# Expert feed-forward, causal attention and a second expert feed-forward with layer norms

A Trainium2 kernel in raw Bass, and a series of changes to it. Each change is traced through the code, then its result is given.

The kernel handles 4096 tokens in three phases: a top-2 expert layer that also forms queries, keys and values, causal attention over 16 groups of four heads, and a projection followed by the expert layer again. Each engine has one instruction queue, written by `sync`, `gpsimd`, `scalar`, `tensor` and `vector`, and semaphore counts order the queues against each other; `at(events)` adds `CREDIT` to a count and takes a negative integer count as zero. The expert phases go through eight chunks of 512 tokens, with transposed activations split into a high and a low part in `xt`. In attention the tensor engine issues the score units of 12 key blocks per group, ScalarE takes their exponentials, Pool masks the diagonal blocks, and `products` follows some blocks behind as `PRODUCTS` sets out. During the last two groups, `lead` callbacks named by `(early, block)` put the start of the second expert phase between the attention steps; an `early` of 0 is the last group.

## The inputs

The reference program's inputs, by name, type and shape:

~~~text
L0_attn_target: float32 [4, 1024, 256]
L0_attn_w_qkv: float32 [256, 768]
L0_attn_w_proj: float32 [256, 256]
L0_attn_b_proj: float32 [256]
L0_attn_ln_gamma: float32 [256]
L0_attn_ln_beta: float32 [256]
L0_ffn_w_router: float32 [8, 256]
L0_ffn_b_router: float32 [8]
L0_ffn_w_experts: float32 [8, 256, 256]
L0_ffn_b_experts: float32 [8, 256]
~~~

## The kernel

This version passes the check below. Parts that the changes do not touch are left out, as marked.

~~~python
from contextlib import ExitStack
import concourse.bass as bass
import numpy as np
from concourse import mybir
F32 = mybir.dt.float32
F32R = mybir.dt.float32r
BF16 = mybir.dt.bfloat16
ALU = mybir.AluOpType
ACT = mybir.ActivationFunctionType
AX = mybir.AxisListType
ds = bass.ds
P = 128
BATCH, SEQ, D = 4, 1024, 256
TOK = BATCH * SEQ
NT = TOK // P
DK = D // P
NE = 8
HEADS, HD = 16, 16
CH = 512
TPC = CH // P
NCH = TOK // CH
EPS = 1e-5
GH = 4
HGS = HEADS // GH
NG = BATCH * HGS
KT = SEQ // P
SLOT = 32
SCALE = HD ** -0.5
MASKED = -1.0e30
ROWS = 6 * HD
MROWS = ROWS + 3
PARTS = ((0, 3), (3, 2), (5, 1))
EPIECES = NE * D // CH
WBANKS = 1 + EPIECES * DK
FIRST = (16, 23, 34, 35)
CREDIT = 8
INVERT_AT = 30
MAXIMA = (3, 3, 2, 3, 5, 4, 4, 3, 4, 3, 4, 1)
MAXIMUM_FIRST = (1, 1, 1, 1, 0, 0, 1, 1, 1, 0, 0, 1)
BEHIND = -2
PRODUCTS = ((0, 0), (1, 2), (3, 1), (6, 1), (8, 2), (8, 1), (0, 0), (7, 2), (8, 1), (0, 0), (2, 1), (0, 1))
def at(events):
    return max(events, 0) + CREDIT if isinstance(events, int) else events + CREDIT
class Group:
    def __init__(self, turn, u):
        self.turn, self.u = turn, u
        self.n = 3 * turn + u
    def __add__(self, k):
# ... lines 49 to 53 left out
def build(nc, x, w_qkv, w_proj, b_proj, ln_gamma, ln_beta, w_router, b_router, w_experts, b_experts, out):
# ... lines 55 to 57 left out
    s.q_parts = nc.dram_tensor("q_parts", (3, D, TOK), BF16).ap()
    s.k_parts = nc.dram_tensor("k_parts", (3, D, TOK), BF16).ap()
    s.att_num = nc.dram_tensor("att_num", (D, TOK), F32).ap()
    s.att_rec = nc.dram_tensor("att_rec", (HEADS, TOK), F32).ap()
# ... lines 62 to 68 left out
    with ExitStack() as ctx:
        def sb(name, shape, dt=F32, scope=ctx):
            return scope.enter_context(nc.sbuf_tensor(name, shape, dt))
# ... lines 72 to 88 left out
        s.banks = [ctx.enter_context(nc.psum_tensor(f"bank{n}", [P, CH], F32)) for n in range(8)]
# ... lines 90 to 115 left out
def ffn(nc, s, ctx, a, first):
    tag = "a" if first else "c"
    offset = s.behind_v if first else s.v_at
    def sb(name, shape, dt=F32):
        nonlocal offset
        here, size = offset, int(np.prod(shape[1:])) * (2 if dt == BF16 else 4)
        offset += -(-size // 32) * 32
        return nc.alloc_sbuf_tensor_at(f"{tag}_{name}", shape, dt, offset=here)
    every = []
    def sem(name):
        every.append(ctx.enter_context(nc.semaphore(f"{tag}_{name}")))
        return every[-1]
    q = Signals()
    if first:
        def once(name):
            return ctx.enter_context(nc.semaphore(name))
# ... lines 132 to 146 left out
    if first:
        q.st2, q.aggr2, q.std2, q.rstd2, q.norm2 = sem("st2"), sem("aggr2"), sem("std2"), sem("rstd2"), sem("norm2")
        q.xh2_ready, q.turned2, q.hi2_ready, q.lo2_ready = sem("xh2_ready"), sem("turned2"), sem("hi2_ready"), sem("lo2_ready")
        q.v_bank, q.v_ready, q.qk_bank = sem("v_bank"), sem("v_ready"), sem("qk_bank")
        q.qk_hi, q.qk_rest, q.qk_mid, q.qk_lo = sem("qk_hi"), sem("qk_rest"), sem("qk_mid"), sem("qk_lo")
        q.stored = s.qk_stored = [sem(f"stored{j}") for j in range(4)]
    else:
        q.num_loaded0, q.num_loaded1, q.att_ready = sem("num_loaded0"), sem("num_loaded1"), sem("att_ready")
        q.proj_bank, q.resid_ready, q.resid_bias, q.xa_ready = sem("proj_bank"), sem("resid_ready"), sem("resid_bias"), sem("xa_ready")
        q.st3, q.aggr3, q.std3, q.rstd3, q.norm3 = sem("st3"), sem("aggr3"), sem("std3"), sem("rstd3"), sem("norm3")
        q.y_ready, q.scaled, q.x_shifted, q.x2_ready = sem("y_ready"), sem("scaled"), sem("x_shifted"), sem("x2_ready")
        q.written = sem("written")
    if first:
        xt = [[sb(f"xt{par}{n}", [P, DK, CH], F32R) for n in range(2)] for par in range(2)]
        s.wqk = [sb(f"wqk{n}", [P, DK, 2 * D], F32R) for n in range(2)]
        s.wv = [sb(f"wv{n}", [P, DK, D], F32R) for n in range(2)]
    else:
        num = [sb(f"num{par}", [P, DK, CH]) for par in range(2)]
        rec = [sb(f"rec{par}", [P, DK, CH]) for par in range(2)]
        att = [sb(f"att{par}", [P, DK, CH]) for par in range(2)]
        resid = sb("resid", [P, TPC, D])
# ... lines 168 to 211 left out
    def slots(engine, slot):
        slot(0, 0, 0)
        with engine.Fori(0, pairs) as i:
            for u in range(1, 3):
                slot(2 * i + u, u % 2, i + u // 2)
        for c in range(1 + 2 * pairs, last_slot + 1):
            slot(c, c % 2, c // 2)
    def takes_first(c, n):
        return first and isinstance(c, int) and c == NCH - 1 and n < FIRST[0] // TPC
    def exists(c):
        return not isinstance(c, int) or 0 <= c < NCH
    def tiles(c):
        return ds(TPC * c, TPC)
# ... lines 225 to 248 left out
    def xs_tile(m):
        return lambda t: s.xs[:, row(m, t), :].rearrange("p a d -> p (a d)")
# ... lines 251 to 264 left out
    def ring_wait(pe, c, i):
        if i >= 4:
            pe.wait_ge(q.combined, at(32 * c + 2 * (i - 3) if exists(c) else 32 * NCH))
            if not exists(c):
                pe.wait_ge(q.qk_rest, at(4 * (c - 2) + (i - 16) + 1))
# ... lines 270 to 273 left out
    def sync(sp):
# ... lines 275 to 304 left out
        def store_parts(m):
            for j in range(4):
                dst = (s.q_parts, s.k_parts)[j // 2]
                sp.wait_ge(q.qk_lo, at(4 * m + j + 1))
                sp.dma_start(dst[:, (j % 2) * P:(j % 2 + 1) * P, ds(CH * m, CH)].rearrange("a p n -> p a n"),
                             part[j][:]).then_inc(q.stored[j], 16)
        def slot(c, par, nth):
            if first:
                if isinstance(c, int) and c == NCH:
                    sp.wait_ge(q.ffn_bank, at(16 * NCH))
                    a.load(sp, Group(0, 1))
                if isinstance(c, int) and c == NCH - 2:
                    for j in range(4):
                        sp.wait_ge(q.stored[j], at(16 * (SEQ // CH)))
                    a.load(sp, Group(0, 0))
                if exists(c - 1):
                    store_parts(c - 1)
            else:
                if exists(c + 3):
                    load_attention(c + 3, 1 - par)
                sp.wait_ge(q.x_ready, at(TPC * c + TPC))
                sp.dma_start(s.out[:, tiles(c), :], s.xs[:, tiles(c), :]).then_inc(q.written, 16)
        if not first:
            def lead(early, block):
# ... lines 329 to 341 left out
        else:
            sp.wait_ge(q.written, at(16 * NCH))
    def gpsimd(pool):
        if first:
            pool.memset(s.ident[:], 0.0).then_inc(q.consts, 1)
            pool.memset(s.before[:], 1.0).then_inc(q.consts, 1)
            pool.memset(s.eps[:], EPS).then_inc(q.consts, 1)
            pool.wait_ge(q.consts, 3)
            pool.affine_select(out=s.ident[:], in_=s.ident[:], compare_op=ALU.not_equal, fill=1.0, base=0,
                               pattern=[[-1, P]], channel_multiplier=1).then_inc(q.consts, 1)
            pool.memset(s.bias_rows[:], 0.0).then_inc(q.bias_zero, 1)
            before = s.before[:].rearrange("p (t e) f -> p t e f", e=NE)
            pool.affine_select(out=before, in_=before, compare_op=ALU.is_gt, fill=0.0, base=0,
                               pattern=[[0, TPC], [1, NE], [-1, NE]], channel_multiplier=0).then_inc(q.consts, 1)
        def clear_masks():
            for par in range(2):
# ... lines 358 to 364 left out
        def low_parts(m):
            for j in range(4):
                pool.wait_ge(q.qk_mid, at(4 * m + j + 1))
                pool.tensor_tensor(part[j][:, 2, :], rest[j % 2][:], part[j][:, 1, :],
                                   ALU.subtract).then_inc(q.qk_lo, 1)
        def add_bias(m):
            pool.wait_ge(q.resid_ready, at(m + 1))
            pool.wait_ge(q.xa_ready, at(2 * m))
            wide = s.bproj[:].unsqueeze(1).broadcast_to([P, TPC, D])
            pool.tensor_tensor(residb[:], resid[:], wide, ALU.add).then_inc(q.resid_bias, 1)
        def shift_x(m):
            pool.wait_ge(q.x2_ready, at(m))
            pool.sem_inc(q.apart, 1)
            pool.tensor_tensor(xb[:], s.xs[:, tiles(m), :], s.beta[:].unsqueeze(1).broadcast_to([P, TPC, D]),
                               ALU.add).then_inc(q.x_shifted, 1)
# ... lines 380 to 382 left out
                               ALU.mult).then_inc(q.scaled, 1)
            pool.wait_ge(q.scaled, at(m + 1))
            pool.wait_ge(q.x_shifted, at(m + 1))
            pool.sem_inc(q.apart, 1)
            pool.tensor_tensor(s.xs[:, tiles(m), :], yg[:], xb[:], ALU.add).then_inc(q.x2_ready, 1)
        def slot(c, par, nth):
            if first:
                if exists(c):
                    add_tiles(c, range(TPC))
                if isinstance(c, int) and c == NCH:
                    pool.wait_ge(q.qk_lo, at(4 * (NCH - 1)))
                    pool.wait_ge(q.ffn_bank, at(16 * NCH))
                    a.ones_keys(pool, 1, 3)
                    pool.wait_ge(q.v_bank, at(2 * NCH))
                    a.ones_keys(pool, 2, 4)
                    a.ones_values(pool, 1, 5)
                if exists(c - 1):
                    low_parts(c - 1)
                if isinstance(c, int) and c == NCH - 2:
                    a.ready_group0(pool)
            else:
                if exists(c + 2):
                    affine_add(c + 2)
                add_tiles(c, (0, 1))
                if exists(c + 3):
                    add_bias(c + 3)
                    shift_x(c + 3)
                add_tiles(c, (2, 3))
        if first:
            clear_masks()
        else:
            def lead(early, block):
                if (early, block) == (0, 1):
                    clear_masks()
                if (early, block) == (1, 4):
                    pool.wait_ge(a.expd, at(a.nexp * (NG - 2)))
                    shift_x(0)
                    add_bias(0)
                if (early, block) == (0, 3):
                    add_bias(1)
                if (early, block) == (0, 4):
                    shift_x(1)
            a.gpsimd(pool, lead)
            add_bias(2)
            shift_x(2)
        slots(pool, slot)
        if first:
            pool.wait_ge(q.qk_bank, at(4 * NCH))
    def scalar(act):
        def weights_hi(banks):
# ... lines 433 to 440 left out
        def split_hi(m, par):
            act.wait_ge(q.turned, at(m + 1))
            act.wait_ge(q.ffn_bank, at(16 * (m - 1)))
            for h in range(DK):
                act.activation(xt[par][0][:, h, :], pt[h][:], ACT.Copy).then_inc(q.hi_ready, 1)
        def logits_out(m):
            act.wait_ge(q.router_done, at(m + 1))
            act.wait_ge(q.logits_turned, at(m))
            act.activation(logits_t[:], pr[0:NE, :], ACT.Identity, bias=s.brouter[:, 0:1]).then_inc(q.logits_ready, 1)
        def mask_out(m, par):
            act.wait_ge(q.mask_turned, at(m + 1))
            act.wait_ge(q.bias_done, at(2 * (m - 1)))
            act.activation(mask_t[par][:], pr_b[:], ACT.Copy).then_inc(q.maskt_ready, 1)
        def bias_out(c, pair):
            act.wait_ge(q.bias_done, at(2 * c + pair + 1))
            act.wait_ge(q.combined, at(8 * (TPC * (c - 1) + 2 * pair + 2)))
            act.activation(ybias[pair][:].rearrange("p t d -> p (t d)"), pb[:], ACT.Copy).then_inc(q.bias_ready, 1)
        def spread(m):
            act.wait_ge(q.xh_ready, at(m))
            inverse_std(act, m, mv, std, ln, q.normed_aggr, q.std_done, q.rstd_done)
        def norm(m):
            act.wait_ge(q.norm_ready, at(m + 1))
            act.wait_ge(q.turned, at(m))
            act.sem_inc(q.apart, 1)
            normalize(act, xh, xs_tile(m), lambda t, n: ln[:, t, n:n + 1], q.xh_ready)
# ... lines 466 to 471 left out
        def split2(m):
            act.wait_ge(q.turned2, at(m + 1))
            act.wait_ge(q.v_bank, at(2 * m))
            act.wait_ge(q.qk_bank, at(4 * m))
            act.wait_ge(q.lo2_ready, at(m))
# ... lines 477 to 479 left out
        def v_out(m):
            for pair in range(2):
                act.wait_ge(q.v_bank, at(2 * m + pair + 1))
                act.sem_inc(q.apart, 1)
                act.activation(s.v_all[:, ds(TPC * m + 2 * pair, 2), :], pt[pair][:].rearrange("p (t d) -> p t d", d=D),
# ... lines 485 to 492 left out
        def residual(m):
            act.wait_ge(q.resid_bias, at(m))
            act.sem_inc(q.apart, 1)
            normalize(act, resid, xs_tile(m), ln2_of(m), q.resid_ready)
        def spread3(m):
            act.wait_ge(q.y_ready, at(m))
            inverse_std(act, m, mv3, std3, ln3, q.aggr3, q.std3, q.rstd3)
        def norm3(m):
# ... lines 501 to 503 left out
            normalize(act, yn, lambda t: xa[:, t, :], lambda t, n: ln3[:, t, n:n + 1], q.y_ready)
        def slot(c, par, nth):
            if exists(c):
                bias_out(c, 0)
            if first and exists(c - 1):
                norm2(c - 1)
            if not first and exists(c + 2):
                norm3(c + 2)
            if exists(c + 1):
                split_hi(c + 1, 1 - par)
                logits_out(c + 1)
            if exists(c):
                bias_out(c, 1)
            if first and exists(c - 1):
                split2(c - 1)
            if not first and exists(c + 3):
                residual(c + 3)
            if exists(c + 2):
                spread(c + 2)
            if exists(c + 1):
                mask_out(c + 1, 1 - par)
            if exists(c + 2):
                norm(c + 2)
            if first and exists(c - 1):
                v_out(c - 1)
                for j in (0, 2):
                    qk_hi(c - 1, j)
                    qk_hi(c - 1, j + 1)
                    qk_mid(c - 1, j)
                    qk_mid(c - 1, j + 1)
        if first:
# ... lines 535 to 539 left out
            act.dma_start(wv_in, s.w_v).then_inc(q.v_in, 16)
            act.wait_ge(q.consts, 3)
            act.activation(unused[:], s.eps[:, 0:1], ACT.Exp)
            weights_hi((0,))
# ... lines 544 to 554 left out
            act.activation(s.wv[0][:], wv_in, ACT.Copy).then_inc(q.wqk_hi, 1)
            mask_out(0, 0)
            spread(1)
            norm(1)
        else:
            def lead(early, block):
                if (early, block) == (1, 6):
                    act.wait_ge(a.v_copied, at(NG))
                    residual(0)
                if (early, block) == (0, 2):
                    residual(1)
                if (early, block) == (0, 1):
                    spread3(0)
                if (early, block) == (0, 4):
                    spread(0)
                    spread3(1)
                if (early, block) == (0, 7):
                    split_hi(0, 0)
                if (early, block) == (0, 9):
                    logits_out(0)
            a.scalar(act, lead)
            mask_out(0, 0)
            spread(1)
            norm(1)
        slots(act, slot)
        if first:
            for j in range(4):
                act.wait_ge(q.stored[j], at(16 * NCH))
    def tensor(pe):
        def turn(m):
            pe.wait_ge(q.xh_ready, at(m + 1))
            if first:
                pe.wait_ge(q.v_ready, at(2 * (m - 2)))
            elif isinstance(m, int):
                pe.wait_ge(q.xa_ready, at(2 * min(m + 2, NCH)))
            else:
                pe.wait_ge(q.xa_ready, at(2 * (m + 2)))
            pe.wait_ge(q.lo_ready, at(2 * m))
            transpose_chunk(pt, xh).then_inc(q.turned, 1)
        def router(m, par):
            pe.wait_ge(q.lo_ready, at(2 * m + 2))
            pe.wait_ge(q.maskt_ready, at(m))
            pair_product(pr[0:NE, :], s.wr, slice(0, NE), xt[par], slice(0, CH), True).then_inc(q.router_done, 1)
# ... lines 598 to 615 left out
        def experts(c, par, t, which=range(4)):
            for n in which:
                ring_wait(pe, c, 4 * t + n)
                pair_product(ring[n][:], s.we, slice(n * CH, (n + 1) * CH), xt[par], slice(t * P, (t + 1) * P),
                             False).then_inc(q.ffn_bank, 1)
                if (t, n) == (TPC - 1, 2) and exists(c + 1):
                    turn_mask(c + 1, 1 - par)
                if takes_first(c, n):
                    if (t, n) == (0, 0):
                        pe.wait_ge(a.consts, at(2))
                        pe.wait_ge(q.maskt_ready, at(NCH))
                    a.first_scores(pe, FIRST[0] // TPC * t + n, FIRST[0] // TPC * t + n + 1)
        def turn2(m):
            pe.wait_ge(q.xh2_ready, at(m + 1))
            pe.wait_ge(q.lo_ready, at(2 * min(m + 3, NCH) if isinstance(m, int) else 2 * (m + 3)))
            pe.wait_ge(q.v_ready, at(2 * m))
            transpose_chunk(pt, xh2).then_inc(q.turned2, 1)
        def values(m):
            pe.wait_ge(q.lo2_ready, at(m + 1))
            for pair in range(2):
                for i in range(2):
                    t = 2 * pair + i
                    last = pair_product(pt[pair][:, i * D:(i + 1) * D], s.wv, slice(0, D), xt2r, slice(t * P, (t + 1) * P),
                                        False)
                last.then_inc(q.v_bank, 1)
        def queries_keys(m, c):
            pe.wait_ge(q.lo2_ready, at(m + 1))
            for j in range(4):
                ring_wait(pe, c, 16 + j)
                pair_product(ring[j][:], s.wqk, slice(j * P, (j + 1) * P), xt2r, slice(0, CH),
                             True).then_inc(q.qk_bank, 1)
        def project(m, par, pairs=(0, 1)):
            pe.wait_ge(q.att_ready, at(m + 1))
            pe.wait_ge(q.lo_ready, at(2 * (m - 1) if not isinstance(m, int) or m > 1 else 0))
            pe.wait_ge(q.xa_ready, at(2 * m))
            for pair in pairs:
                for i in range(2):
                    for h in range(DK):
                        t = 2 * pair + i
                        last = nc.tensor.matmul(pt[pair][:, i * D:(i + 1) * D], att[par][:, h, t * P:(t + 1) * P],
                                                s.wp[:, h, :], start=(h == 0), stop=(h == DK - 1))
                last.then_inc(q.proj_bank, 1)
        def slot(c, par, nth):
            if not first and exists(c + 2):
                project(c + 2, par)
            if first and isinstance(c, int) and c == 0:
                experts(0, 0, 0, (0, 1))
                turn_mask(0, 0)
                experts(0, 0, 0, (2,))
                pe.wait_ge(q.bias_placed, 16 * 3 * TPC)
                bias(0, 0, 0)
                experts(0, 0, 0, (3,))
                pe.wait_ge(q.wqk_lo, 2)
# ... lines 669 to 677 left out
            if first and not exists(c):
                pe.wait_ge(q.bias_ready, at(2 * NCH))
                pe.wait_ge(q.qk_rest, at(4 * (NCH - 1)))
                a.first_scores(pe, FIRST[0], FIRST[1])
            if first and exists(c - 1):
# ... lines 683 to 714 left out
        if first:
            pe.wait_ge(q.consts, 4)
            turn_weights(range(5))
            turn(0)
# ... lines 719 to 721 left out
            turn_logits(0)
            pe.wait_ge(q.w_lo, WBANKS)
        else:
            def lead(early, block):
                if (early, block) == (1, 10):
                    pe.wait_ge(a.mread, at(a.max_banks))
                    project(0, 0, (0,))
                if (early, block) == (1, 11):
                    project(0, 0, (1,))
                if (early, block) == (0, 2):
                    project(1, 1, (0,))
                    project(1, 1, (1,))
                if (early, block) == (0, 7):
                    turn(0)
                if (early, block) == (0, 9):
                    router(0, 0)
                if (early, block) == (0, 10):
                    turn_logits(0)
            a.tensor(pe, lead)
            turn_mask(0, 0)
            pe.wait_ge(a.expd, at(a.nexp * NG))
            pe.wait_ge(a.o_copied, at(2 * NG))
        slots(pe, slot)
        if first:
            pe.wait_ge(q.v_ready, at(2 * NCH))
            pe.wait_ge(q.qk_rest, at(4 * NCH))
    def vector(dve):
        def weights_lo(banks):
            for k in banks:
# ... lines 751 to 759 left out
        def bias_parts():
# ... lines 761 to 767 left out
            dve.tensor_tensor(be_part[:, 2, :], be_rest[:], be_part[:, 1, :], ALU.subtract).then_inc(q.bias_step, 1)
        def norm(m):
            if first and isinstance(m, int) and m <= 2:
                dve.wait_ge(q.x_in[m], 16)
                dve.sem_inc(q.apart, 1)
            if not first:
                dve.wait_ge(q.x2_ready, at(m + 1))
                dve.sem_inc(q.apart, 1)
            norm_stats(dve, xs_tile(m), m, st, mv, q.normed_stats, q.normed_aggr)
        def scale(m):
            norm_scale(dve, m, mv, ln, q.rstd_done, q.norm_ready)
        def norm2(m):
# ... lines 780 to 782 left out
            norm_scale(dve, m, mv2, s.ln2[:, tiles(m), :], q.rstd2, q.norm2)
        def split_lo(m, par):
            for h in range(DK):
                dve.wait_ge(q.hi_ready, at(2 * m + h + 1))
                dve.tensor_tensor(xt[par][1][:, h, :], pt[h][:], xt[par][0][:, h, :].bitcast(F32),
                                  ALU.subtract).then_inc(q.lo_ready, 1)
# ... lines 789 to 794 left out
        def ranks(m, par):
            dve.wait_ge(q.logits_turned, at(m + 1))
            dve.tensor_copy(logits[:], pr[:, 0:TPC * NE]).then_inc(q.logits_copied, 1)
            dve.wait_ge(q.logits_copied, at(m + 1))
            other = logits[:].rearrange("p (t e) -> p t e", e=NE).unsqueeze(2).broadcast_to([P, TPC, NE, NE])
            own = logits[:].unsqueeze(2).broadcast_to([P, TPC * NE, NE])
            wide = lambda a: a[:].rearrange("p (t e) f -> p t e f", e=NE)
            own4 = own.rearrange("p (t e) f -> p t e f", e=NE)
            dve.tensor_tensor(wide(eq), other, own4, ALU.is_equal).then_inc(q.rank_step, 1)
            dve.tensor_tensor(wide(gt), other, own4, ALU.is_gt).then_inc(q.rank_step, 1)
            dve.wait_ge(q.rank_step, at(5 * m + 1))
            dve.tensor_tensor(wins[:], eq[:], s.before[:], ALU.mult).then_inc(q.rank_step, 1)
            dve.wait_ge(q.rank_step, at(5 * m + 3))
            dve.tensor_tensor(eq[:], wins[:], gt[:], ALU.add).then_inc(q.rank_step, 1)
            dve.wait_ge(q.rank_step, at(5 * m + 4))
            dve.tensor_reduce(rank[:], eq[:], AX.X, ALU.add).then_inc(q.rank_step, 1)
            dve.wait_ge(q.rank_step, at(5 * m + 5))
            dve.wait_ge(q.mask_zero, at(2))
            dve.wait_ge(q.mask_turned, at(m - 1))
            copies = rank[:].rearrange("p (t e) -> p t e", e=NE).unsqueeze(2).broadcast_to([P, TPC, 3, NE])
            dve.tensor_scalar(mask[par][:, :, 0:3 * NE].rearrange("p t (a e) -> p t a e", e=NE), copies,
                              2.0, 0.5, ALU.is_lt, ALU.mult).then_inc(q.mask_ready, 1)
        def combine(c, par, t):
            done = 8 * (TPC * c + t)
            for n in range(4):
                dve.wait_ge(q.ffn_bank, at(16 * c + 4 * t + n + 1))
                if n == 0:
                    dve.wait_ge(q.bias_ready, at(2 * c + t // 2 + 1))
# ... lines 823 to 836 left out
        def qk_rests(m):
            for j in range(4):
                dve.wait_ge(q.qk_hi, at(4 * m + j + 1))
                dve.wait_ge(q.qk_lo, at(4 * m + j - 1))
                dve.tensor_tensor(rest[j % 2][:], ring[j][:], part[j][:, 0, :], ALU.subtract).then_inc(q.qk_rest, 1)
        def attended(m, par, nth):
            dve.wait_ge((q.num_loaded0, q.num_loaded1)[par], at(16 * 3 * (nth + 1)))
            dve.wait_ge(q.proj_bank, at(2 * (m - 1)))
            dve.tensor_tensor(att[par][:], num[par][:], rec[par][:], ALU.mult).then_inc(q.att_ready, 1)
        def add_residual(m):
            dve.wait_ge(q.resid_bias, at(m + 1))
            dve.wait_ge(q.y_ready, at(m))
            for pair in range(2):
                dve.wait_ge(q.proj_bank, at(2 * m + pair + 1))
                dve.tensor_tensor(xa[:, 2 * pair:2 * pair + 2, :], pt[pair][:].rearrange("p (t d) -> p t d", d=D),
                                  residb[:, 2 * pair:2 * pair + 2, :], ALU.add).then_inc(q.xa_ready, 1)
            dve.wait_ge(q.xa_ready, at(2 * m + 2))
            norm_stats(dve, lambda t: xa[:, t, :], m, st3, mv3, q.st3, q.aggr3)
        def scale3(m):
            norm_scale(dve, m, mv3, ln3, q.rstd3, q.norm3)
        def slot(c, par, nth):
            if first and exists(c - 1):
                norm2(c - 1)
            if first and not exists(c):
                a.first_reads(dve, FIRST[0], FIRST[1])
            if not first and exists(c + 2):
                add_residual(c + 2)
                scale3(c + 2)
            if exists(c):
                combine(c, par, 0)
            if exists(c + 1):
                split_lo(c + 1, 1 - par)
            if exists(c):
                combine(c, par, 1)
            if not first and exists(c + 3):
                attended(c + 3, 1 - par, nth + 1 + par)
            if exists(c):
                combine(c, par, 2)
            if exists(c + 1):
                ranks(c + 1, 1 - par)
            if first and exists(c - 1):
                split2(c - 1)
            if first and not exists(c):
                a.first_reads(dve, FIRST[1], FIRST[3])
            if exists(c + 2):
                norm(c + 2)
                scale(c + 2)
            if exists(c):
                combine(c, par, 3)
            if first and exists(c - 1):
                qk_rests(c - 1)
        if first:
            norm(0)
            bias_parts()
            scale(0)
            dve.wait_ge(q.consts, 5)
            dve.sem_inc(q.apart, 1)
            dve.tensor_copy(s.ident_b[:], s.ident[:]).then_inc(q.consts, 1)
            weights_lo(range(5))
            split_lo(0, 0)
# ... lines 897 to 904 left out
        else:
            def scale_tiles(dst, src, ln_, done):
                for t in range(TPC):
                    last = dve.tensor_scalar(dst[:, t, :], src(t), ln_[:, t, 0:1], ln_[:, t, 1:2], ALU.mult, ALU.add)
                last.then_inc(done, 1)
            def sublayer(m):
                dve.wait_ge(q.norm3, at(m + 1))
                dve.wait_ge(q.x2_ready, at(m))
                dve.sem_inc(q.apart, 1)
                scale_tiles(yn, lambda t: xa[:, t, :], ln3, q.y_ready)
                dve.wait_ge(q.y_ready, at(m + 1))
                dve.tensor_tensor(yg[:], yn[:], s.gamma[:].unsqueeze(1).broadcast_to([P, TPC, D]),
                                  ALU.mult).then_inc(q.scaled, 1)
                dve.wait_ge(q.scaled, at(m + 1))
                dve.wait_ge(q.x_shifted, at(m + 1))
                dve.sem_inc(q.apart, 1)
                dve.tensor_tensor(s.xs[:, tiles(m), :], yg[:], xb[:], ALU.add).then_inc(q.x2_ready, 1)
            def lead(early, block):
                if (early, block) == (1, 24):
                    dve.wait_ge(a.v_copied, at(NG))
                    attended(0, 0, 0)
                    attended(1, 1, 0)
                if (early, block) == (0, 0):
                    add_residual(0)
                    scale3(0)
                    sublayer(0)
                    norm(0)
                    add_residual(1)
                    scale(0)
                    dve.wait_ge(q.norm_ready, at(1))
                    scale_tiles(xh, xs_tile(0), ln, q.xh_ready)
                    scale3(1)
                    sublayer(1)
                    split_lo(0, 0)
                    attended(2, 0, 1)
                    dve.wait_ge(q.resid_bias, at(2))
                    dve.sem_inc(q.apart, 1)
                    scale_tiles(resid, xs_tile(2), s.ln2[:, tiles(2), :], q.resid_ready)
                if (early, block) == (0, 2):
                    ranks(0, 0)
                    norm(1)
                    scale(1)
            a.vector(dve, lead)
        slots(dve, slot)
    f = Signals()
    f.every = every
    f.sync, f.gpsimd, f.scalar, f.tensor, f.vector = sync, gpsimd, scalar, tensor, vector
    return f
def query_blocks():
    for i in range(KT):
        for lo in range(0, (i + 1) * P, CH):
            width = min(CH, (i + 1) * P - lo)
            yield i, lo, width, CH // width, lo + width == (i + 1) * P
def key_blocks():
# ... lines 959 to 962 left out
def max_units():
    return [(i, lo, width, range(c, c + hp), diagonal) for i, lo, width, hp, diagonal in query_blocks()
            for c in range(0, GH, hp)]
def paced(exps, maxima, maximum_first):
    steps, done = [], 0
    for n in range(exps):
# ... lines 969 to 974 left out
def attention(nc, s, ctx):
# ... lines 976 to 992 left out
    def sem(name):
        every.append(ctx.enter_context(nc.semaphore(f"b_{name}")))
        return every[-1]
# ... lines 996 to 1028 left out
    def slots(slot):
        for g in range(NG):
            slot(Group(0, 0) + g)
    def exists(g):
        return not isinstance(g.n, int) or 0 <= g.n < NG
# ... lines 1034 to 1049 left out
    def load(sp, g):
        sp.wait_ge(escore, at(nexp * (g.n - 2)))
        head, tok = (g.n % HGS) * (GH * HD), (g.n // HGS) * SEQ
        for part, (piece, reps) in enumerate(PARTS):
            q_src = s.q_parts[part, ds(head, GH * HD), ds(tok, SEQ)].rearrange("(c r) n -> r c n", r=HD)
            for a in range(reps):
                sp.dma_start(qs[g.u][piece + a:ROWS:6, :, :], q_src).then_inc(loaded[g.u], 16)
                k_src = s.k_parts[a, ds(head, GH * HD), ds(tok, SEQ)].rearrange("(c r) n -> r c n", r=HD)
                sp.dma_start(ks[g.u][piece + a:ROWS:6, :, :], k_src).then_inc(loaded[g.u], 16)
    def copy_values(pool, g):
        src = s.v_all[:, ds((g.n // HGS) * KT, KT), ds((g.n % HGS) * (GH * HD), GH * HD)]
        pool.tensor_copy(vs[g.n % 2][:, :, :, 0:HD], src.rearrange("p j (c r) -> p j c r", r=HD)).then_inc(v_copied, 1)
    def ones_values(pool, u, nth):
        pool.memset(vs[u][:, :, :, HD:SLOT], 1.0).then_inc(vones, 1)
        pool.wait_ge(vones, at(nth))
    def ones_keys(pool, u, nth):
        pool.memset(ks[u][ROWS:MROWS, :, :], 1.0).then_inc(vones, 1)
        pool.wait_ge(vones, at(nth))
    def ready_group0(pool):
        pool.memset(below[:], 0.0).then_inc(consts, 1)
        pool.wait_ge(consts, at(1))
        pool.affine_select(out=masked_b[:], in_=masked_b[:], compare_op=ALU.is_ge, fill=MASKED, base=0,
                           pattern=[[-1, P]], channel_multiplier=1).then_inc(consts, 1)
        pool.wait_ge(consts, at(2))
        ones_values(pool, 0, 1)
        ones_keys(pool, 0, 2)
        copy_values(pool, Group(0, 0))
    def max_scores(pe, entry, position, bank):
        g, n = entry
        pe.wait_ge(mread, at(position - 2))
        if n is None:
            pe.wait_ge(mfinal, at(g.n + 1))
            nc.tensor.transpose(ms[bank][0:GH * KT, 0:P], neg1[g.u][:].rearrange("p c i -> p (c i)"),
                                s.ident[:]).then_inc(mscore, 1)
            return
# ... lines 1085 to 1091 left out
    def max_read(dve, entry, position, bank):
# ... lines 1093 to 1120 left out
        if n == len(munits) - 1:
            dve.wait_ge(mread, at(position + 1))
            late = neg1[g.u][:, :, CH // P:KT]
            dve.tensor_tensor(late, late, neg2[g.u][:], ALU.min).then_inc(mfinal, 1)
    def first_bank(position):
        return 0 if position < FIRST[0] else position % 3
# ... lines 1127 to 1134 left out
    def sync(sp, lead):
# ... lines 1136 to 1140 left out
        def store(g):
            head, tok = (g.n % HGS) * (GH * HD), (g.n // HGS) * SEQ
            sp.wait_ge(o_copied, at(2 * g.n + 2))
            for c in range(GH):
                sp.dma_start(s.att_num[ds(head + c * HD, HD), ds(tok, SEQ)],
                             oev[g.n % 2][SLOT * c:SLOT * c + HD, :]).then_inc(stored[g.u], 16)
                sp.dma_start(den[g.u][SLOT * c:SLOT * (c + 1), :],
                             oev[g.n % 2][SLOT * c + HD:SLOT * c + HD + 1, :]).then_inc(den_placed[g.u], 16)
        def store_inverse(g):
            tok = (g.n // HGS) * SEQ
            sp.wait_ge(inverted, at(g.n + 1))
            for c in range(GH):
                dst = s.att_rec[ds((g.n % HGS) * GH + c, 1), ds(tok, SEQ)].rearrange("a (p n) -> (a p) n", p=SLOT)
                sp.dma_start(dst, rcp[g.u][SLOT * c:SLOT * (c + 1), :]).then_inc(rec_stored[g.u], 16)
        place_maxima(Group(0, 0))
        for one in s.qk_stored:
            sp.wait_ge(one, at(16 * NCH))
        def slot(g):
            if exists(g + 2):
                load(sp, g + 2)
            lead_step(lead, g, -1)
            if exists(g + (-1)):
                store(g + (-1))
            lead_step(lead, g, 0)
            if exists(g + 1):
                place_maxima(g + 1)
            if exists(g + (-1)):
                store_inverse(g + (-1))
        slots(slot)
        store(Group(0, 0) + (NG - 1))
        store_inverse(Group(0, 0) + (NG - 1))
        for u in range(3):
            sp.wait_ge(stored[u], at(16 * GH * len(range(u, NG, 3))))
            sp.wait_ge(rec_stored[u], at(16 * GH * len(range(u, NG, 3))))
    def gpsimd(pool, lead):
        def slot(g):
            for b, (j, half, start, width) in enumerate(keys):
                if b in sel_blocks:
                    pool.wait_ge(expd, at(nexp * g.n + unit0[b + 1]))
                    pool.sem_inc(apart, 1)
                    part = probs[b % 4][:, :, 0:P]
                    pool.affine_select(out=part, in_=part, compare_op=ALU.is_ge, fill=0.0, base=0,
                                       pattern=[[0, GH], [1, P]], channel_multiplier=-1).then_inc(kept, 1)
                if b == 2 and exists(g + 1):
                    pool.wait_ge(summed, at(nkb * g.n))
                    copy_values(pool, g + 1)
                lead_step(lead, g, b)
        slots(slot)
    def scalar(act, lead):
        def copy_out(g, half):
            act.wait_ge(summed, at(nkb * g.n + (4 if half == 0 else nkb)))
            if exists(g + (-2)):
                old = g + (-2)
                act.wait_ge(stored[old.u], at(16 * GH * (old.turn + 1)))
                act.wait_ge(den_placed[old.u], at(16 * GH * (old.turn + 1)))
            act.activation(oev[g.n % 2][:, half * CH:(half + 1) * CH], os_[half][:], ACT.Copy).then_inc(o_copied, 1)
        def slot(g):
            for b, (j, half, start, width) in enumerate(keys):
                for n, heads in enumerate(eunits[b]):
                    unit = unit0[b] + n
                    act.wait_ge(escore, at(nexp * g.n + unit + 1))
                    if n == 0:
                        act.wait_ge(summed, at(nkb * g.n + b - 3))
                    hp = len(heads)
                    act.activation(probs[b % 4][:, heads[0]:heads[0] + hp, 0:width],
                                   es[exp_bank(g, unit)][:, 0:hp * width].rearrange("p (h w) -> p h w", w=width),
                                   ACT.Exp, scale=SCALE).then_inc(expd, 1)
                if b == 1 and exists(g + (-1)):
                    copy_out(g + (-1), 1)
                if b == 5:
                    copy_out(g, 0)
                lead_step(lead, g, b)
        slots(slot)
        copy_out(Group(0, 0) + (NG - 1), 1)
    def tensor(pe, lead):
# ... lines 1216 to 1227 left out
        def products(g, b):
            j, half, start, width = keys[b]
            pe.wait_ge(expd, at(nexp * g.n + unit0[b + 1]))
            if b in sel_blocks:
                pe.wait_ge(kept, at(len(sel_blocks) * g.n + sel_blocks.index(b) + 1))
            if b == 0:
                pe.wait_ge(v_copied, at(g.n + 1))
# ... lines 1235 to 1239 left out
                                        stop=(j == (half + 1) * CH // P - 1))
            last.then_inc(summed, 1)
        first_scores(pe, FIRST[-1], len(first_stream))
        pe.wait_ge(vones, at(5))
        def slot(g):
            lead_step(lead, g, -1)
            entries = list(enumerate(stream(g)))
            block = BEHIND
            for b in range(nkb):
                steps = paced(len(eunits[b]), MAXIMA[b], MAXIMUM_FIRST[b])
                here, count = PRODUCTS[b]
                unit = 0
                for n in range(len(steps) + 1):
                    if n == min(here, len(steps)):
                        for _ in range(count):
                            if block >= 0:
                                products(g, block)
                            elif exists(g + (-1)):
                                products(g + (-1), nkb + block)
                            block += 1
                    if n < len(steps) and not steps[n]:
                        exp_unit(g, b, unit)
                        unit += 1
                    elif n < len(steps) and entries:
                        at, entry = entries.pop(0)
                        max_scores(pe, entry, *place(g, at))
                lead_step(lead, g, b)
            assert not entries and block == nkb + BEHIND
# ... lines 1268 to 1270 left out
    def vector(dve, lead):
# ... lines 1272 to 1276 left out
        def slot(g):
            for at, entry in enumerate(stream(g)):
                max_read(dve, entry, *place(g, at))
                lead_step(lead, g, at)
                if at == min(INVERT_AT, len(stream(g)) - 1) and exists(g + (-1)):
                    invert(g + (-1))
            if not stream(g):
                lead_step(lead, g, 0)
            if not stream(g) and exists(g + (-1)):
                invert(g + (-1))
        slots(slot)
        lead(0, 2)
        invert(Group(0, 0) + (NG - 1))
    a.nexp, a.v_copied, a.mread, a.expd, a.o_copied, a.stored, a.rec_stored = nexp, v_copied, mread, expd, o_copied, stored, rec_stored
    a.max_banks = place(Group(0, 0) + (NG - 2), len(stream(Group(0, 0) + (NG - 2))) - 1)[0] + 1
    a.v_read, a.load, a.ready_group0, a.first_scores, a.first_reads = v_copied, load, ready_group0, first_scores, first_reads
    a.consts, a.ones_keys, a.ones_values = consts, ones_keys, ones_values
    a.sync, a.gpsimd, a.scalar, a.tensor, a.vector = sync, gpsimd, scalar, tensor, vector
    return a
INPUTS = ("L0_attn_target", "L0_attn_w_qkv", "L0_attn_w_proj", "L0_attn_b_proj", "L0_attn_ln_gamma", "L0_attn_ln_beta",
          "L0_ffn_w_router", "L0_ffn_b_router", "L0_ffn_w_experts", "L0_ffn_b_experts")
def kernel(**inputs):
    import numpy as np
    import concourse.bacc as bacc
    from concourse.bass_utils import run_bass_kernel_spmd
    nc = bacc.Bacc("TRN2", target_bir_lowering=False, num_devices=1)
    arrays, args = {}, []
    for name in INPUTS:
        a = np.ascontiguousarray(inputs[name])
        arrays[name] = a
        args.append(nc.dram_tensor(name, a.shape, mybir.dt.from_np(a.dtype), kind="ExternalInput").ap())
    out = nc.dram_tensor("out", (BATCH, SEQ, D), F32, kind="ExternalOutput").ap()
# ... lines 1309 to 1312 left out
~~~

## The check

Each version is built for the chip and then run in the instruction-level simulator with its race detector on. The run must end, and the outputs must be finite and agree with the reference within bounds. A version can fail by a data race (a PSUM bank conflict among them), a semaphore race, a deadlock, NaN or inf, wrong values, a read of memory that it has not written, or a refusal by the build. The simulator fills memory that was never written with NaN and refuses most reads of bytes that still belong to an earlier tile.

## Change 1, to the kernel above

~~~diff
--- before.py
+++ after.py
@@ -36,6 +36,7 @@
 CREDIT = 8
 INVERT_AT = 30
 MAXIMA = (3, 3, 2, 3, 5, 4, 4, 3, 4, 3, 4, 1)
+LAST_MAXIMA = (3, 3, 2, 2, 3, 3, 3, 3, 2, 1, 0, 0)
 MAXIMUM_FIRST = (1, 1, 1, 1, 0, 0, 1, 1, 1, 0, 0, 1)
 BEHIND = -2
 PRODUCTS = ((0, 0), (1, 2), (3, 1), (6, 1), (8, 2), (8, 1), (0, 0), (7, 2), (8, 1), (0, 0), (2, 1), (0, 1))
@@ -155,7 +156,7 @@
         q.proj_bank, q.resid_ready, q.resid_bias, q.xa_ready = sem("proj_bank"), sem("resid_ready"), sem("resid_bias"), sem("xa_ready")
         q.st3, q.aggr3, q.std3, q.rstd3, q.norm3 = sem("st3"), sem("aggr3"), sem("std3"), sem("rstd3"), sem("norm3")
         q.y_ready, q.scaled, q.x_shifted, q.x2_ready = sem("y_ready"), sem("scaled"), sem("x_shifted"), sem("x2_ready")
-        q.written = sem("written")
+        q.written, q.closing = sem("written"), sem("closing")
     if first:
         xt = [[sb(f"xt{par}{n}", [P, DK, CH], F32R) for n in range(2)] for par in range(2)]
         s.wqk = [sb(f"wqk{n}", [P, DK, 2 * D], F32R) for n in range(2)]
@@ -389,13 +390,6 @@
             if first:
                 if exists(c):
                     add_tiles(c, range(TPC))
-                if isinstance(c, int) and c == NCH:
-                    pool.wait_ge(q.qk_lo, at(4 * (NCH - 1)))
-                    pool.wait_ge(q.ffn_bank, at(16 * NCH))
-                    a.ones_keys(pool, 1, 3)
-                    pool.wait_ge(q.v_bank, at(2 * NCH))
-                    a.ones_keys(pool, 2, 4)
-                    a.ones_values(pool, 1, 5)
                 if exists(c - 1):
                     low_parts(c - 1)
                 if isinstance(c, int) and c == NCH - 2:
@@ -561,16 +555,17 @@
                 if (early, block) == (1, 6):
                     act.wait_ge(a.v_copied, at(NG))
                     residual(0)
-                if (early, block) == (0, 2):
+                if (early, block) == (1, 10):
                     residual(1)
                 if (early, block) == (0, 1):
                     spread3(0)
-                if (early, block) == (0, 4):
+                if (early, block) == (0, 5):
                     spread(0)
-                    spread3(1)
                 if (early, block) == (0, 7):
                     split_hi(0, 0)
                 if (early, block) == (0, 9):
+                    spread3(1)
+                if (early, block) == (0, 10):
                     logits_out(0)
             a.scalar(act, lead)
             mask_out(0, 0)
@@ -1059,20 +1054,19 @@
     def copy_values(pool, g):
         src = s.v_all[:, ds((g.n // HGS) * KT, KT), ds((g.n % HGS) * (GH * HD), GH * HD)]
         pool.tensor_copy(vs[g.n % 2][:, :, :, 0:HD], src.rearrange("p j (c r) -> p j c r", r=HD)).then_inc(v_copied, 1)
-    def ones_values(pool, u, nth):
-        pool.memset(vs[u][:, :, :, HD:SLOT], 1.0).then_inc(vones, 1)
-        pool.wait_ge(vones, at(nth))
-    def ones_keys(pool, u, nth):
+    def ones(pool, u):
+        if u < 2:
+            pool.memset(vs[u][:, :, :, HD:SLOT], 1.0).then_inc(vones, 1)
+            pool.wait_ge(vones, at(2 * u + 1))
         pool.memset(ks[u][ROWS:MROWS, :, :], 1.0).then_inc(vones, 1)
-        pool.wait_ge(vones, at(nth))
+        pool.wait_ge(vones, at(min(2 * u + 2, 5)))
     def ready_group0(pool):
         pool.memset(below[:], 0.0).then_inc(consts, 1)
         pool.wait_ge(consts, at(1))
         pool.affine_select(out=masked_b[:], in_=masked_b[:], compare_op=ALU.is_ge, fill=MASKED, base=0,
                            pattern=[[-1, P]], channel_multiplier=1).then_inc(consts, 1)
         pool.wait_ge(consts, at(2))
-        ones_values(pool, 0, 1)
-        ones_keys(pool, 0, 2)
+        ones(pool, 0)
         copy_values(pool, Group(0, 0))
     def max_scores(pe, entry, position, bank):
         g, n = entry
@@ -1173,6 +1167,8 @@
             sp.wait_ge(stored[u], at(16 * GH * len(range(u, NG, 3))))
             sp.wait_ge(rec_stored[u], at(16 * GH * len(range(u, NG, 3))))
     def gpsimd(pool, lead):
+        for u in (1, 2):
+            ones(pool, u)
         def slot(g):
             for b, (j, half, start, width) in enumerate(keys):
                 if b in sel_blocks:
@@ -1290,7 +1286,7 @@
     a.nexp, a.v_copied, a.mread, a.expd, a.o_copied, a.stored, a.rec_stored = nexp, v_copied, mread, expd, o_copied, stored, rec_stored
     a.max_banks = place(Group(0, 0) + (NG - 2), len(stream(Group(0, 0) + (NG - 2))) - 1)[0] + 1
     a.v_read, a.load, a.ready_group0, a.first_scores, a.first_reads = v_copied, load, ready_group0, first_scores, first_reads
-    a.consts, a.ones_keys, a.ones_values = consts, ones_keys, ones_values
+    a.consts = consts
     a.sync, a.gpsimd, a.scalar, a.tensor, a.vector = sync, gpsimd, scalar, tensor, vector
     return a
 INPUTS = ("L0_attn_target", "L0_attn_w_qkv", "L0_attn_w_proj", "L0_attn_b_proj", "L0_attn_ln_gamma", "L0_attn_ln_beta",
~~~

The change moves the `ones` fills of `ks[1]`, `vs[1]` and `ks[2]` into attention's `gpsimd`, drops their explicit waits, and reschedules four calls in `scalar`'s `lead`. Two things are to be checked: whether each moved fill follows the last use of the bytes it overwrites and precedes the tensor engine's reads, and whether `spread3(1)` at block 9 can be reached while `split_lo(0, 0)` waits behind `scale3(1)`.

`ones` now stands on the Pool queue behind `low_parts(7)` and `pool.wait_ge(q.qk_bank, at(4 * NCH))`. For the last chunk `queries_keys` passes `ring_wait` only with `combined` at `32 * NCH`, so all 128 expert products are done. `low_parts(7)` waits for `qk_mid` 32, which ScalarE issues behind `v_out(7)` and its `v_bank` wait for 16. The `vs[1]` fill spans all partitions and is waited for at `vones` 3. A Pool core finishes one share before the next, states the Trainium skill's GPSIMD Engine Reference, so `low_parts(7)` is over before the `ks[1]` fill. All five fills precede the score units and the products of every attention slot, which follow `pe.wait_ge(vones, at(5))`.

`spread3(1)` needs `y_ready` 1 from `sublayer(0)` and the statistics of `add_residual(1)`, both queued ahead of `scale3(1)`. ScalarE gets there through `spread(0)`, which takes `norm(0)`, and `split_hi(0, 0)`, whose `turn(0)` takes `xh_ready` 1 and `xa_ready` 4, again from ahead of `scale3(1)`. The tensor engine first waits for `split_lo(0, 0)` in `router(0, 0)`, behind block 9's scores. ScalarE therefore reaches block 9 and releases `scale3(1)`.

Verdict: it passes the check.

Result: the version passed the check.

## Change 2, to the kernel above

This one passes the check and is taken as given; some later changes start from it.

~~~diff
--- before.py
+++ after.py
@@ -36,6 +36,7 @@
 CREDIT = 8
 INVERT_AT = 30
 MAXIMA = (3, 3, 2, 3, 5, 4, 4, 3, 4, 3, 4, 1)
+LAST_MAXIMA = (3, 3, 2, 2, 3, 3, 3, 3, 2, 1, 0, 0)
 MAXIMUM_FIRST = (1, 1, 1, 1, 0, 0, 1, 1, 1, 0, 0, 1)
 BEHIND = -2
 PRODUCTS = ((0, 0), (1, 2), (3, 1), (6, 1), (8, 2), (8, 1), (0, 0), (7, 2), (8, 1), (0, 0), (2, 1), (0, 1))
@@ -418,7 +419,7 @@
                     pool.wait_ge(a.expd, at(a.nexp * (NG - 2)))
                     shift_x(0)
                     add_bias(0)
-                if (early, block) == (0, 3):
+                if (early, block) == (0, 0):
                     add_bias(1)
                 if (early, block) == (0, 4):
                     shift_x(1)
@@ -561,7 +562,7 @@
                 if (early, block) == (1, 6):
                     act.wait_ge(a.v_copied, at(NG))
                     residual(0)
-                if (early, block) == (0, 2):
+                if (early, block) == (1, 10):
                     residual(1)
                 if (early, block) == (0, 1):
                     spread3(0)
@@ -656,7 +657,7 @@
                                                 s.wp[:, h, :], start=(h == 0), stop=(h == DK - 1))
                 last.then_inc(q.proj_bank, 1)
         def slot(c, par, nth):
-            if not first and exists(c + 2):
+            if not first and exists(c + 2) and not (isinstance(c, int) and c == 0):
                 project(c + 2, par)
             if first and isinstance(c, int) and c == 0:
                 experts(0, 0, 0, (0, 1))
@@ -728,16 +729,18 @@
                     project(0, 0, (0,))
                 if (early, block) == (1, 11):
                     project(0, 0, (1,))
-                if (early, block) == (0, 2):
+                if (early, block) == (0, 1):
                     project(1, 1, (0,))
+                if (early, block) == (0, 3):
                     project(1, 1, (1,))
-                if (early, block) == (0, 7):
+                if (early, block) == (0, 6):
                     turn(0)
-                if (early, block) == (0, 9):
+                if (early, block) == (0, 8):
                     router(0, 0)
                 if (early, block) == (0, 10):
                     turn_logits(0)
             a.tensor(pe, lead)
+            project(2, 0)
             turn_mask(0, 0)
             pe.wait_ge(a.expd, at(a.nexp * NG))
             pe.wait_ge(a.o_copied, at(2 * NG))
@@ -843,15 +846,19 @@
             dve.wait_ge((q.num_loaded0, q.num_loaded1)[par], at(16 * 3 * (nth + 1)))
             dve.wait_ge(q.proj_bank, at(2 * (m - 1)))
             dve.tensor_tensor(att[par][:], num[par][:], rec[par][:], ALU.mult).then_inc(q.att_ready, 1)
-        def add_residual(m):
+        def add_both(m):
             dve.wait_ge(q.resid_bias, at(m + 1))
             dve.wait_ge(q.y_ready, at(m))
             for pair in range(2):
                 dve.wait_ge(q.proj_bank, at(2 * m + pair + 1))
                 dve.tensor_tensor(xa[:, 2 * pair:2 * pair + 2, :], pt[pair][:].rearrange("p (t d) -> p t d", d=D),
                                   residb[:, 2 * pair:2 * pair + 2, :], ALU.add).then_inc(q.xa_ready, 1)
+        def stats3(m):
             dve.wait_ge(q.xa_ready, at(2 * m + 2))
             norm_stats(dve, lambda t: xa[:, t, :], m, st3, mv3, q.st3, q.aggr3)
+        def add_residual(m):
+            add_both(m)
+            stats3(m)
         def scale3(m):
             norm_scale(dve, m, mv3, ln3, q.rstd3, q.norm3)
         def slot(c, par, nth):
@@ -920,29 +927,31 @@
                 dve.sem_inc(q.apart, 1)
                 dve.tensor_tensor(s.xs[:, tiles(m), :], yg[:], xb[:], ALU.add).then_inc(q.x2_ready, 1)
             def lead(early, block):
-                if (early, block) == (1, 24):
+                if (early, block) == (1, 22):
                     dve.wait_ge(a.v_copied, at(NG))
                     attended(0, 0, 0)
+                if (early, block) == (1, 24):
                     attended(1, 1, 0)
                 if (early, block) == (0, 0):
                     add_residual(0)
                     scale3(0)
                     sublayer(0)
                     norm(0)
-                    add_residual(1)
+                    add_both(1)
                     scale(0)
                     dve.wait_ge(q.norm_ready, at(1))
                     scale_tiles(xh, xs_tile(0), ln, q.xh_ready)
+                    stats3(1)
+                    attended(2, 0, 1)
+                    split_lo(0, 0)
                     scale3(1)
                     sublayer(1)
-                    split_lo(0, 0)
-                    attended(2, 0, 1)
+                    norm(1)
+                if (early, block) == (0, 2):
                     dve.wait_ge(q.resid_bias, at(2))
                     dve.sem_inc(q.apart, 1)
                     scale_tiles(resid, xs_tile(2), s.ln2[:, tiles(2), :], q.resid_ready)
-                if (early, block) == (0, 2):
                     ranks(0, 0)
-                    norm(1)
                     scale(1)
             a.vector(dve, lead)
         slots(dve, slot)
@@ -1246,7 +1255,7 @@
             entries = list(enumerate(stream(g)))
             block = BEHIND
             for b in range(nkb):
-                steps = paced(len(eunits[b]), MAXIMA[b], MAXIMUM_FIRST[b])
+                steps = paced(len(eunits[b]), (MAXIMA if exists(g + 2) else LAST_MAXIMA)[b], MAXIMUM_FIRST[b])
                 here, count = PRODUCTS[b]
                 unit = 0
                 for n in range(len(steps) + 1):
~~~

## Change 3, on top of change 2

~~~diff
--- before.py
+++ after.py
@@ -735,9 +735,9 @@
                     project(1, 1, (1,))
                 if (early, block) == (0, 6):
                     turn(0)
-                if (early, block) == (0, 8):
+                if (early, block) == (0, 9):
                     router(0, 0)
-                if (early, block) == (0, 10):
+                if (early, block) == (0, 11):
                     turn_logits(0)
             a.tensor(pe, lead)
             project(2, 0)
@@ -942,16 +942,16 @@
                     dve.wait_ge(q.norm_ready, at(1))
                     scale_tiles(xh, xs_tile(0), ln, q.xh_ready)
                     stats3(1)
+                    split_lo(0, 0)
                     attended(2, 0, 1)
-                    split_lo(0, 0)
+                    dve.wait_ge(q.resid_bias, at(2))
+                    dve.sem_inc(q.apart, 1)
+                    scale_tiles(resid, xs_tile(2), s.ln2[:, tiles(2), :], q.resid_ready)
+                if (early, block) == (0, 2):
+                    ranks(0, 0)
                     scale3(1)
                     sublayer(1)
                     norm(1)
-                if (early, block) == (0, 2):
-                    dve.wait_ge(q.resid_bias, at(2))
-                    dve.sem_inc(q.apart, 1)
-                    scale_tiles(resid, xs_tile(2), s.ln2[:, tiles(2), :], q.resid_ready)
-                    ranks(0, 0)
                     scale(1)
             a.vector(dve, lead)
         slots(dve, slot)
~~~

The change puts `router` and `turn_logits` one block later, and moves `scale3(1)`, `sublayer(1)` and `norm(1)` behind `ranks(0, 0)`, with the `resid` scaling ahead of them. Two things are to be checked: whether `ranks(0, 0)` can receive `logits_turned` without any engine waiting on work queued behind it, and whether `resid` is rewritten only after `add_bias(1)` has read it.

`ranks(0, 0)` waits for `logits_turned` 1 from `turn_logits(0)` at block 11. Ahead of that the tensor engine has `turn(0)` at block 6, needing `xh_ready` 1 and `xa_ready` 4, and `router(0, 0)` at block 9, needing `lo_ready` 2. ScalarE has `spread(0)` and `spread3(1)` at block 4, `split_hi(0, 0)` at block 7 and `logits_out(0)` at block 9. What these take from VectorE is `sublayer(0)`, `norm(0)`, `add_both(1)`, the `xh` scaling, `stats3(1)` and `split_lo(0, 0)`, all queued before `ranks(0, 0)`. The work behind it, `scale3(1)` to `scale(1)`, feeds `shift_x(2)` on Pool and `spread(1)` and `norm(1)` on ScalarE, which are called after `a.gpsimd` and `a.scalar`. Nothing that leads to `logits_turned` is queued behind those calls.

`residual(0)` and `residual(1)` raise `resid_ready` to 2. `add_bias(1)` reads `resid` after that and raises `resid_bias` to 2 when it completes. VectorE passes `dve.wait_ge(q.resid_bias, at(2))` directly before it scales into `resid`, so the old rows have been read. Its last tile raises `resid_ready` to 3, the count that `add_bias(2)` awaits.

Verdict: it passes the check.

Result: the version passed the check.

## Change 4, on top of change 2

~~~diff
--- before.py
+++ after.py
@@ -419,7 +419,7 @@
                     pool.wait_ge(a.expd, at(a.nexp * (NG - 2)))
                     shift_x(0)
                     add_bias(0)
-                if (early, block) == (0, 0):
+                if (early, block) == (0, 3):
                     add_bias(1)
                 if (early, block) == (0, 4):
                     shift_x(1)
@@ -562,20 +562,20 @@
                 if (early, block) == (1, 6):
                     act.wait_ge(a.v_copied, at(NG))
                     residual(0)
-                if (early, block) == (1, 10):
+                if (early, block) == (0, 2):
                     residual(1)
                 if (early, block) == (0, 1):
                     spread3(0)
-                if (early, block) == (0, 4):
+                if (early, block) == (0, 5):
                     spread(0)
-                    spread3(1)
                 if (early, block) == (0, 7):
                     split_hi(0, 0)
+                    spread3(1)
                 if (early, block) == (0, 9):
                     logits_out(0)
             a.scalar(act, lead)
+            spread(1)
             mask_out(0, 0)
-            spread(1)
             norm(1)
         slots(act, slot)
         if first:
~~~

The change returns `add_bias(1)` and `residual(1)` to later blocks, delays `spread(0)` and `spread3(1)`, and runs `spread(1)` before `mask_out(0, 0)`. Two things are to be checked: whether `add_both(1)` gets `resid_bias` in time for `turn(0)` at block 6 without a cycle of waits, and whether `spread(1)` finds `normed_aggr` and a free `ln` without needing `mask_out(0, 0)` first.

`add_both(1)` waits for `resid_bias` 2 from `add_bias(1)`, now at block 3 on Pool, which waits for `resid_ready` 2 and `xa_ready` 2. `residual(1)` at block 2 gives the first after `resid_bias` 1, which `add_bias(0)` raised a group earlier; `add_residual(0)` gives the second. `proj_bank` 3 and 4 come from `project(1, 1, ...)` at blocks 1 and 3. `turn(0)` at block 6 also needs `xh_ready` 1, hence `scale(0)` and `spread(0)` at block 5. Block 5's scores are issued ahead of `turn(0)`, and `spread(0)` takes `norm(0)`, queued ahead of `add_both(1)`. Each wait points to work queued earlier.

`spread(1)` waits for `xh_ready` 1, raised by the scaling into `xh`, the last reader of chunk 0's `ln`. Its `normed_aggr` comes from `norm(1)`, which closes the `(0, 0)` step behind `sublayer(1)`. That step needs `rstd3` 2 from `spread3(1)` at block 7, fed by `stats3(1)` ahead of `split_lo(0, 0)`, and `x_shifted` 2 from block 4. `mask_out(0, 0)` supplies only `maskt_ready` and `mask_t`, and `spread(1)` takes neither.

Verdict: it passes the check.

Result: the version passed the check.

## Change 5, on top of change 3

~~~diff
--- before.py
+++ after.py
@@ -566,12 +566,13 @@
                     residual(1)
                 if (early, block) == (0, 1):
                     spread3(0)
-                if (early, block) == (0, 4):
+                if (early, block) == (0, 5):
                     spread(0)
-                    spread3(1)
                 if (early, block) == (0, 7):
                     split_hi(0, 0)
                 if (early, block) == (0, 9):
+                    spread3(1)
+                if (early, block) == (0, 10):
                     logits_out(0)
             a.scalar(act, lead)
             mask_out(0, 0)
~~~

The change delays `spread(0)` to block 5, `spread3(1)` to block 9 and `logits_out(0)` to block 10 of the last group on the scalar engine. Two things are to be checked: whether `spread3(1)` signals `rstd3` without depending on anything the vector engine runs after `scale3(1)`, and whether `logits_out(0)` can run between `router(0, 0)` and `turn_logits(0)` without a cycle of waits.

`spread3(1)` waits for `y_ready` 1 and takes chunk 1's statistics. On VectorE `sublayer(0)` raises `y_ready` and `stats3(1)` follows the `xh` scaling; both stand ahead of `split_lo(0, 0)`, while `scale3(1)` stands behind `ranks(0, 0)`. ScalarE comes to block 9 through `spread(0)` at block 5, which takes `norm(0)`, and `split_hi(0, 0)` at block 7, which takes `turned` from `turn(0)`. Block 5's scores are issued before `turn(0)` at block 6, and block 9's before `router(0, 0)`, the first tensor wait for `lo_ready` 2. `rstd3` therefore reaches 2 with nothing taken from behind `scale3(1)`.

`router(0, 0)` ends block 9; its `lo_ready` 2 comes from `split_lo(0, 0)`, fed by `split_hi(0, 0)` at block 7. `logits_out(0)` waits for `router_done` 1 after block 10's exponentials. Those need 7 sums of the group, and `PRODUCTS` has issued 8 before block 10. `turn_logits(0)` ends block 11, behind every score that ScalarE needs for block 10. `ranks(0, 0)` then gets `logits_turned`, and `scale3(1)` behind it finds `rstd3` at 2.

Verdict: it passes the check.

Result: the version passed the check.

## Change 6, on top of change 3

~~~diff
--- before.py
+++ after.py
@@ -391,7 +391,6 @@
                 if exists(c):
                     add_tiles(c, range(TPC))
                 if isinstance(c, int) and c == NCH:
-                    pool.wait_ge(q.qk_lo, at(4 * (NCH - 1)))
                     pool.wait_ge(q.ffn_bank, at(16 * NCH))
                     a.ones_keys(pool, 1, 3)
                     pool.wait_ge(q.v_bank, at(2 * NCH))
@@ -566,12 +565,13 @@
                     residual(1)
                 if (early, block) == (0, 1):
                     spread3(0)
-                if (early, block) == (0, 4):
+                if (early, block) == (0, 5):
                     spread(0)
-                    spread3(1)
                 if (early, block) == (0, 7):
                     split_hi(0, 0)
                 if (early, block) == (0, 9):
+                    spread3(1)
+                if (early, block) == (0, 10):
                     logits_out(0)
             a.scalar(act, lead)
             mask_out(0, 0)
~~~

The change removes the `qk_lo` wait before `ones_keys(pool, 1, 3)` and delays `spread(0)`, `spread3(1)` and `logits_out(0)` in the scalar engine's lead. Two things are to be checked: whether the fill of `ks[1]` is ordered after every earlier access to its bytes and after the Pool instructions of `low_parts`, and whether `spread3(1)` at block 9 can supply `rstd3` to `scale3(1)` without a cycle of waits.

`ones_keys(pool, 1, 3)` fills rows 96 to 98 of `ks[1]` in slot 8. The Pool work just before it is `low_parts(6)` in slot 7, whose four subtractions write `part[j][:, 2, :]` on 128 partitions and raise `qk_lo` to 25, 26, 27 and 28. The wait that is left, `ffn_bank` at 128, counts expert products, and `ring_wait` holds those on `combined`, not on `qk_lo`. `qk_rests(6)` waits for `qk_lo` 26 at j = 3, so no wait ahead of the fill covers the last two subtractions.

Consecutive Pool instructions are no barrier between its cores, states the Trainium skill's GPSIMD Engine Reference. Core 6 writes partitions 96 to 111 of `part[3]`, while the fill starts at partition 96 with only three channels, and no wait keeps another core from serving it while core 6 still writes. Both can write the same 16 partitions at once, whichever bytes they name.

`spread3(1)` at block 9 takes `y_ready` 1 and `stats3(1)`, both ahead of `split_lo(0, 0)`, and `router(0, 0)` follows block 9's scores, so `scale3(1)` gets `rstd3`. The unordered fill of `ks[1]` remains a data race on Pool.

Verdict: it fails with a data race.

Result: the version failed with a data race.

~~~text
RaceCondition: Serialization hazard (Pool instruction with Q7 core 6 writing SBUF partitions 96-111 then Pool instruction with Q7 core 0 writing SBUF partitions 96-111): the earlier instruction is Pool instruction #78 and engine Pool is only synchronized with Pool instructions through #76 when the current instruction issues; two Q7 cores both reading, or both writing, the same 16 SBUF partitions at the same time can corrupt data and hang the Pool engine (seen on trn2 hardware). Make the Pool engine wait for the earlier instruction's completion before it issues the current one.
Earlier instruction:
[cut]
~~~
